# A change to a kernel

A Trainium2 kernel in raw Bass. Each change is traced through the code before it is run; then its result is given, and at the end why.

## The inputs

The reference program's inputs, by name, type and shape:

~~~text
L0_attn_x: float32 [2, 1024, 128]
L0_attn_w_qkv: float32 [384, 128]
L0_attn_w_out: float32 [128, 128]
L0_attn_b_out: float32 [128]
L0_ffn_Wg: float32 [128, 8]
L0_ffn_w1: float32 [128, 512]
L0_ffn_w2: float32 [512, 128]
L1_attn_in_proj_w: float32 [512, 128]
L1_attn_in_proj_b: float32 [512]
L1_attn_conv_w: float32 [256, 1, 4]
L1_attn_conv_b: float32 [256]
L1_attn_x_proj_w: float32 [40, 256]
L1_attn_dt_proj_w: float32 [256, 8]
L1_attn_dt_proj_b: float32 [256]
L1_attn_A_log: float32 [256, 16]
L1_attn_D_param: float32 [256]
L1_attn_out_proj_w: float32 [128, 256]
L1_attn_out_proj_b: float32 [128]
L1_ffn_w_up: float32 [512, 128]
L1_ffn_w_down: float32 [128, 512]
~~~

## The kernel

This version passes the check below. Parts that the changes do not touch are left out, as marked.

~~~python
from contextlib import ExitStack
import concourse.bass as bass
from concourse import mybir
F32 = mybir.dt.float32
BF16 = mybir.dt.bfloat16
ALU = mybir.AluOpType
ACT = mybir.ActivationFunctionType
AX = mybir.AxisListType
P = 128
CH = 512
TPC = CH // P
LN_EPS = 1e-5
RMS_EPS = 1e-8
F32_EPS = 1.1920928955078125e-07
MASKED = -1.0e30
FREE = 2
def macaron_kernel(nc, x_in, w_qkvT, w_outT, b_out, Wg, w1, w2, in_wT, in_b, conv_w, conv_b,
                   xp_wT, dt_wT, dt_b, A_log, D_param, op_wT, op_b, upT, downT, out):
    B, L, D = x_in.shape
    T = B * L
    NT = T // P
    NC = T // CH
    TPB = L // P
    E = Wg.shape[1]
    DFF = w1.shape[1]
    KB = DFF // P
    H, HD, WIN = 16, 8, 64
    JG = 4
    HPG = H // JG
    DI = in_wT.shape[1] // 2
    HV = DI // P
    DC = conv_w.shape[1]
    NS = A_log.shape[1]
    RK = dt_wT.shape[0]
    KS3 = 3 * 2 * NS
    x_src = x_in.rearrange("b (t p) d -> p (b t) d", p=P)
    x_dst = out.rearrange("b (t p) d -> p (b t) d", p=P)
    with ExitStack() as ctx:
        def sb(name, shape, dt=F32):
            return ctx.enter_context(nc.sbuf_tensor(name, shape, dt))
        def sem(name):
            return ctx.enter_context(nc.semaphore(name))
# ... lines 43 to 55 left out
        wx = sb("wx", [P, HV, KS3 + RK])
        wdt = sb("wdt", [P, DI])
        bdt = sb("bdt", [P, HV])
        alog = sb("alog", [P, HV * NS])
        aneg = sb("aneg", [P, HV * NS])
        dpar = sb("dpar", [P, HV])
        wop = sb("wop", [P, HV, P])
        bop = sb("bop", [1, P])
        ident = sb("ident", [P, P])
        identb = sb("identb", [P, P], BF16)
        ones = sb("ones", [P, P])
        mask = sb("mask", [P, NT, P], BF16)
        qmask = sb("qmask", [P, HPG])
        sel = sb("sel", [KS3, 2 * NS, P], BF16)
        diagD = sb("diagD", [P, HV, P])
# ... lines 71 to 82 left out
        xn = sb("xn", [P, CH])
        xT = sb("xT", [P, CH])
        hT = sb("hT", [P, KB, CH])
        hsq = sb("hsq", [P, KB, CH])
# ... lines 87 to 93 left out
        aw = sb("aw", [P, DFF])
        asum = sb("asum", [P, 2])
        thr = sb("thr", [P, 4])
        xw = sb("xw", [P, P // 2 + P])
        qm = sb("qm", [P, HPG, P])
        kT = sb("kT", [P, P // 2 + P])
        va = sb("va", [P, 2, H, HD + 1])
        ssub = sb("ssub", [P, JG, HPG * P])
        pT = sb("pT", [P, 2, HPG * P])
# ... lines 103 to 106 left out
        xb = sb("xb", [P, 2, HV, DC - 1 + CH])
        cacc = sb("cacc", [P, HV, CH])
        u = sb("u", [P, HV, T])
        g = sb("g", [P, HV, T])
        s3 = sb("s3", [KS3, L], BF16)
        hi3 = sb("hi3", [KS3, L], BF16)
        r3 = sb("r3", [KS3, L])
        xd = sb("xd", [P, L])
        delta = sb("delta", [P, HV, L])
        ea = sb("ea", [P, HV, L])
        eb = sb("eb", [P, HV, L])
        du = sb("du", [P, HV, L])
        dBu = sb("dBu", [P, HV, L])
        dA = [sb("dA", [P, HV, L]), ea]
        hst = [sb("hst", [P, HV, L]), eb]
        hC = sb("hC", [P, HV, L])
        Cs = sb("Cs", [P, 2, L])
        bank = [ctx.enter_context(nc.psum_tensor(f"bank{i}", [P, 512], F32)) for i in range(4)]
        bk45 = ctx.enter_context(nc.psum_tensor("bk45", [P, 1024], F32))
        bk67 = ctx.enter_context(nc.psum_tensor("bk67", [P, 1024], F32))
# ... lines 127 to 140 left out
        def layer_norm_semaphores(name, ternary=False):
            return {
                "stats": sem(name + "_stats"),
                "ln_step": sem(name + "_lnstep"),
                "nscale": sem(name + "_nscale") if ternary else None,
                "veps": sem(name + "_veps"),
                "rstd": sem(name + "_rstd"),
                "xn": sem(name + "_xn"),
                "xpose": sem(name + "_xpose"),
            }
# ... lines 151 to 174 left out
        ter1 = Ffn("ter1", True, wup, wdn, ACT.Gelu)
        at = {k: sem("at_" + k) for k in (
            "xw", "xsh", "qkv", "qk", "v", "s", "max", "sub",
            "p", "pt", "pts", "pvg", "pv", "rden", "cx", "cxt", "cxs", "op", "xupd", "ksh")} | layer_norm_semaphores("at")
        m1 = {k: sem("m1_" + k) for k in (
            "xT", "proj", "xb", "cstep", "conv", "u", "g")} | layer_norm_semaphores("m1")
        m2 = {k: sem("m2_" + k) for k in (
            "xp", "s3step", "r3", "xd", "dt", "ea", "eb", "ln", "dstep", "delta",
            "B", "C", "Cs", "mul", "yg", "op", "xupd")}
        dA_done = [sem(f"dA_done{h}") for h in range(HV)]
        scanned = [sem(f"scanned{h}") for h in range(HV)]
        hC_done = [sem(f"hC_done{h}") for h in range(HV)]
        reduced = [sem(f"reduced{h}") for h in range(HV)]
        def xs(tok0, n):
            return x[:, bass.ds(tok0, n)]
        carried = [0]
        def carry_wait_vector():
            carried[0] += 1
            nc.vector.tensor_copy(carrier[:, carried[0]:carried[0] + 1], half[:, 0:1])
        def stepper(eng, s, base):
            count = [0]
            def link(ins):
                count[0] += 1
                ins.then_inc(s, 1)
                eng.wait_ge(s, base + count[0])
            return link
        LN_DVE = {False: 1, True: 4}
# ... lines 202 to 240 left out
        def ffn_vector(dve, f, before, count):
            dve.wait_ge(before, count)
            def gate(c):
                link = stepper(dve, f.gstep, c * 8)
                dve.wait_ge(f.logit, c + 1)
                carry_wait_vector()
                for i in range(TPC):
                    last = nc.vector.max(top[:, i, :], psG[:, i * 8:(i + 1) * 8])
                link(last)
                nc.vector.tensor_tensor(topd[:, :, :], top[:, :, :], top[:, :, 0:1].to_broadcast([P, TPC, 8]),
                                        ALU.subtract).then_inc(f.topd, 1)
                dve.wait_ge(f.tope, c + 1)
                link(nc.vector.tensor_reduce(gz[:, 0, :], tope[:, :, :], AX.X, ALU.add))
                link(nc.vector.reciprocal(gz[:, 1, :], gz[:, 0, :]))
                link(nc.vector.tensor_tensor(g12[:, :, :], tope[:, :, 0:2],
                                             gz[:, 1, :].rearrange("p (i o) -> p i o", o=1).to_broadcast([P, TPC, 2]),
                                             ALU.mult))
                link(nc.vector.tensor_tensor(gz[:, 2, :], g12[:, :, 0], g12[:, :, 1], ALU.add))
                link(nc.vector.tensor_scalar(gz[:, 3, :], gz[:, 2, :], F32_EPS, 2.0, ALU.max, ALU.mult))
                link(nc.vector.reciprocal(gz[:, 4, :], gz[:, 3, :]))
                link(nc.vector.tensor_tensor(gn[:, :, :], g12[:, :, :],
                                             gz[:, 4, :].rearrange("p (i o) -> p i o", o=1).to_broadcast([P, TPC, 2]),
                                             ALU.mult))
                nc.vector.tensor_tensor(gs[:, :], gn[:, :, 0], gn[:, :, 1], ALU.add).then_inc(f.scale, 1)
            def rms(c):
                link = stepper(dve, f.gstep, c * 2)
                dve.wait_ge(f.ssq, c + 1 + FREE)
                nc.vector.tensor_scalar(gz[:, 0, :], psG[:, 0:TPC], 1.0 / DFF, None, ALU.mult).then_inc(f.gsum, 1)
                dve.wait_ge(f.rms, c + 1)
                link(nc.vector.tensor_scalar(gz[:, 2, :], gz[:, 1, :], RMS_EPS, 2.0, ALU.add, ALU.mult))
                link(nc.vector.reciprocal(gs[:, :], gz[:, 2, :]))
            def update(c):
                dve.wait_ge(f.down, c + 1)
                if not f.ternary:
                    dve.wait_ge(f.scale, c + 1)
                for i in range(TPC):
                    at_ = c * CH + i * D
                    last = nc.vector.scalar_tensor_tensor(out=xs(at_, D), in0=psD[:, i * D:(i + 1) * D],
                                                          scalar=gs[:, i:i + 1], in1=xs(at_, D),
                                                          op0=ALU.mult, op1=ALU.add)
                last.then_inc(f.xupd, 1)
            side = rms if f.ternary else gate
            t_ = f.ternary
            ln_stats(dve, f.ln, 0, 0, TPC, t_)
            ln_apply(dve, f.ln, 0, 0, TPC, t_)
            ln_stats(dve, f.ln, 1, CH, TPC, t_)
            with dve.Fori(0, NC - 2) as c:
                ln_apply(dve, f.ln, c + 1, c * CH + CH, TPC, t_)
                ln_stats(dve, f.ln, c + 2, c * CH + 2 * CH, TPC, t_)
                side(c)
                update(c)
            ln_apply(dve, f.ln, NC - 1, (NC - 1) * CH, TPC, t_)
            for c in range(NC - 2, NC):
                side(c)
                update(c)
        def ffn_pool(pool, f):
            def squares(c):
                for k in range(KB):
                    pool.wait_ge(f.h, c * KB + k + 1)
                    if not isinstance(c, int) or c > 0:
                        pool.wait_ge(f.ssq, c + FREE)
                    nc.gpsimd.tensor_tensor(hsq[:, k, :], hT[:, k, :], hT[:, k, :], ALU.mult).then_inc(f.hsq, 1)
            def root(c):
                pool.wait_ge(f.gsum, c + 1)
                nc.gpsimd.tensor_tensor(gz[:, 1, :], gz[:, 0, :], half[:, 0:TPC], ALU.pow).then_inc(f.rms, 1)
            ln_pool(pool, f.ln, 0, TPC, f.ternary)
            ln_pool(pool, f.ln, 1, TPC, f.ternary)
            with pool.Fori(0, NC - 2) as c:
                if f.ternary:
                    squares(c)
                ln_pool(pool, f.ln, c + 2, TPC, f.ternary)
                if f.ternary:
                    root(c)
            if f.ternary:
                for c in range(NC - 2, NC):
                    squares(c)
                    root(c)
# ... lines 318 to 372 left out
            def gate(c):
                act.wait_ge(f.topd, c + 1 + FREE)
                nc.scalar.activation(tope[:, :, :], topd[:, :, :], ACT.Exp).then_inc(f.tope, 1)
# ... lines 376 to 417 left out
                nc.vector.tensor_tensor(xs(t * D, D), psP, xs(t * D, D), ALU.add).then_inc(at["xupd"], 1)
# ... lines 419 to 432 left out
        def attn_pool(pool):
            with pool.Fori(0, NT) as t:
                ln_pool(pool, at, t, 1, False)
# ... lines 436 to 589 left out
        CPB = L // CH
        PROJ = 2 * HV
# ... lines 592 to 641 left out
            def chunk(c, r, last):
                if r > 0:
                    act.wait_ge(m1["xb"], c * HV + FREE)
                    for h in range(HV):
                        i = nc.scalar.copy(xb[:, r, h, 0:DC - 1], xb[:, r - 1, h, CH:CH + DC - 1])
                for h in range(HV):
                    act.wait_ge(m1["proj"], c * PROJ + h + 1)
                    nc.scalar.activation(xb[:, r, h, DC - 1:], bank[h][:, :], ACT.Identity,
                                         bias=bin_[:, h:h + 1]).then_inc(m1["xb"], 1)
                act.wait_ge(m1["proj"], (c + 1) * PROJ)
                for h in range(HV):
                    i = nc.scalar.activation(g[:, h, bass.ds(c * CH, CH)], bank[HV + h][:, :], ACT.Silu,
                                             bias=bin_[:, HV + h:HV + h + 1])
                i.then_inc(m1["g"], 1)
                if not last:
                    copy_xT(act, m1["xpose"], m1["xT"], m1["proj"], (c + 1) * PROJ, c + 1)
                act.wait_ge(m1["conv"], c + 1)
                for h in range(HV):
                    i = nc.scalar.activation(u[:, h, bass.ds(c * CH, CH)], cacc[:, h, :], ACT.Silu)
                i.then_inc(m1["u"], 1)
# ... lines 662 to 668 left out
        def ssm2_vector(dve):
            with dve.Fori(0, B) as b:
                link = stepper(dve, m2["s3step"], b * 3)
                dve.wait_ge(m2["xd"], b + 1)
                link(nc.vector.tensor_tensor(r3[:, :], bk45[0:KS3, :], hi3[:, :], ALU.subtract))
                nc.vector.tensor_copy(s3[2 * NS:4 * NS, :], r3[2 * NS:4 * NS, :])
                link(nc.vector.tensor_copy(hi3[4 * NS:KS3, :], r3[4 * NS:KS3, :]))
                link(nc.vector.tensor_tensor(s3[4 * NS:KS3, :], r3[4 * NS:KS3, :], hi3[4 * NS:KS3, :], ALU.subtract))
                nc.vector.tensor_copy(s3[0:2 * NS, :], hi3[0:2 * NS, :]).then_inc(m2["r3"], 1)
                link = stepper(dve, m2["dstep"], b * 5)
                dve.wait_ge(m2["ea"], b + 1)
                for h in range(HV):
                    for r in range(CPB):
                        last = nc.vector.tensor_scalar(delta[:, h, r * CH:(r + 1) * CH], bank[h * CPB + r][:, :],
                                                       bdt[:, h:h + 1], 0.0, ALU.add, ALU.max)
                link(last)
                dve.wait_ge(m2["eb"], b + 1)
                link(nc.vector.tensor_scalar(ea[:, :, :], eb[:, :, :], 1.0, -1.0, ALU.add, ALU.add))
                dve.wait_ge(m2["ln"], b + 1)
                link(nc.vector.tensor_tensor(delta[:, :, :], delta[:, :, :], du[:, :, :], ALU.add))
                link(nc.vector.tensor_tensor(eb[:, :, :], eb[:, :, :], ea[:, :, :], ALU.subtract))
                link(nc.vector.tensor_tensor(delta[:, :, :], delta[:, :, :], eb[:, :, :], ALU.add))
                nc.vector.tensor_tensor(du[:, :, :], delta[:, :, :], u[:, :, bass.ds(b * L, L)],
                                        ALU.mult).then_inc(m2["delta"], 1)
                dve.wait_ge(m2["delta"], b + 1)
                carry_wait_vector()
                with dve.Fori(0, NS // 2) as pair:
                    for q in range(2):
                        k = b * NS + pair * 2 + q
                        dve.wait_ge(m2["B"], k + 1)
                        for h in range(HV):
                            dve.wait_ge(scanned[h], k + FREE)
                            nc.vector.tensor_tensor(dBu[:, h, :], bk45[:, :], du[:, h, :], ALU.mult
                                                    ).then_inc(m2["mul"], 1)
                        for h in range(HV):
                            dve.wait_ge(m2["mul"], k * HV + h + 1 + FREE)
                            dve.wait_ge(dA_done[h], k + 1)
                            dve.wait_ge(hC_done[h], k - 1 + FREE)
                            nc.vector.tensor_tensor_scan(hst[q][:, h, :], dA[q][:, h, :], dBu[:, h, :], 0.0,
                                                         ALU.mult, ALU.add).then_inc(scanned[h], 1)
                for h in range(HV):
                    dve.wait_ge(reduced[h], (b + 1) * NS + FREE)
                    for r in range(CPB):
                        last = nc.vector.tensor_tensor(hC[:, h, r * CH:(r + 1) * CH], bank[h * CPB + r][:, :],
                                                       g[:, h, bass.ds(b * L + r * CH, CH)], ALU.mult)
                last.then_inc(m2["yg"], 1)
                dve.wait_ge(m2["op"], b + 1)
                nc.vector.tensor_tensor(xs(b * L, L), bk45[:, :], xs(b * L, L), ALU.add).then_inc(m2["xupd"], 1)
        def ssm2_pool(pool):
            with pool.Fori(0, B) as b:
                with pool.Fori(0, NS // 2) as pair:
                    for q in range(2):
                        k = b * NS + pair * 2 + q
                        pool.wait_ge(m2["Cs"], k + 1 + FREE)
                        for h in range(HV):
                            pool.wait_ge(scanned[h], k + 1 + FREE)
                            pool.wait_ge(reduced[h], k + FREE)
                            nc.gpsimd.tensor_tensor(hC[:, h, :], hst[q][:, h, :], Cs[:, q, :], ALU.mult
                                                    ).then_inc(hC_done[h], 1)
        def ssm2_tensor(pe):
            pe.wait_ge(m1["u"], NC + FREE)
            with pe.Fori(0, B) as b:
                pe.wait_ge(m2["xupd"], b + FREE)
                for r in range(CPB):
                    for h in range(HV):
                        last = nc.tensor.matmul(bk45[0:KS3 + RK, r * CH:(r + 1) * CH], wx[:, h, :],
                                                u[:, h, bass.ds(b * L + r * CH, CH)], start=(h == 0), stop=(h == HV - 1))
                last.then_inc(m2["xp"], 1)
                pe.wait_ge(m2["xd"], b + 1)
                for h in range(HV):
                    for r in range(CPB):
                        last = nc.tensor.matmul(bank[h * CPB + r][:, :], wdt[KS3:KS3 + RK, h * P:(h + 1) * P],
                                                xd[KS3:KS3 + RK, r * CH:(r + 1) * CH], start=True, stop=True)
                last.then_inc(m2["dt"], 1)
                pe.wait_ge(m2["r3"], b + 1)
                pe.wait_ge(m2["delta"], b + 1)
                for h in range(HV):
                    for r in range(CPB):
                        nc.tensor.matmul(bank[h * CPB + r][:, :], diagD[:, h, :], u[:, h, bass.ds(b * L + r * CH, CH)],
                                         start=True, stop=False, skip_group_check=True)
                def spread_B(n):
                    k = b * NS + n
                    pe.wait_ge(m2["mul"], k * HV + FREE)
                    for r in range(CPB):
                        last = nc.tensor.matmul(bk45[:, r * CH:(r + 1) * CH], sel[:, n, :], s3[:, r * CH:(r + 1) * CH],
                                                start=True, stop=True)
                    last.then_inc(m2["B"], 1)
                def spread_C(n):
                    k = b * NS + n
                    pe.wait_ge(m2["Cs"], k + FREE)
                    for r in range(CPB):
                        last = nc.tensor.matmul(bk67[:, r * CH:(r + 1) * CH], sel[:, n + NS, :],
                                                s3[:, r * CH:(r + 1) * CH], start=True, stop=True)
                    last.then_inc(m2["C"], 1)
                def reduce(n, h):
                    pe.wait_ge(hC_done[h], b * NS + n + 1 + FREE)
                    for r in range(CPB):
                        last = nc.tensor.matmul(bank[h * CPB + r][:, :], ident[:, :], hC[:, h, r * CH:(r + 1) * CH],
                                                start=False, stop=True, skip_group_check=True)
                    last.then_inc(reduced[h], 1)
                for n in range(2):
                    spread_B(n)
                    spread_C(n)
                with pe.Fori(2, NS) as n:
                    reduce(n - 2, 0)
                    spread_B(n)
                    reduce(n - 2, 1)
                    spread_C(n)
                for n in range(NS - 2, NS):
                    for h in range(HV):
                        reduce(n, h)
                pe.wait_ge(m2["yg"], b + 1)
                for t in range(TPB):
                    o = bk45[:, t * P:(t + 1) * P]
                    nc.tensor.matmul(o, ones[0:1, :], bop[0:1, :], start=True, stop=False)
                    for h in range(HV):
                        last = nc.tensor.matmul(o, hC[:, h, t * P:(t + 1) * P], wop[:, h, :],
                                                start=False, stop=(h == HV - 1))
                last.then_inc(m2["op"], 1)
        def ssm2_scalar(act):
            nc.scalar.preload_act_table_set("natural_log_exp_and_others")
            with act.Fori(0, B) as b:
                act.wait_ge(m2["xp"], b + 1)
                nc.scalar.copy(hi3[:, :], bk45[0:KS3, :])
                nc.scalar.copy(xd[KS3:KS3 + RK, :], bk45[KS3:KS3 + RK, :]).then_inc(m2["xd"], 1)
                act.wait_ge(m2["dt"], b + 1)
                for h in range(HV):
                    for r in range(CPB):
                        last = nc.scalar.activation(ea[:, h, r * CH:(r + 1) * CH], bank[h * CPB + r][:, :], ACT.Abs,
                                                    bias=bdt[:, h:h + 1])
                last.then_inc(m2["ea"], 1)
                act.wait_ge(m2["ea"], b + 1)
                nc.scalar.activation(eb[:, :, :], ea[:, :, :], ACT.Exp, scale=-1.0).then_inc(m2["eb"], 1)
                act.wait_ge(m2["eb"], b + 1)
                nc.scalar.activation(du[:, :, :], eb[:, :, :], ACT.Ln, bias=1.0).then_inc(m2["ln"], 1)
                act.wait_ge(m2["delta"], b + 1)
                with act.Fori(0, NS // 2) as pair:
                    for q in range(2):
                        n = pair * 2 + q
                        k = b * NS + n
                        for h in range(HV):
                            act.wait_ge(scanned[h], k - 1 + FREE)
                            nc.scalar.activation(dA[q][:, h, :], delta[:, h, :], ACT.Exp,
                                                 scale=aneg[:, bass.ds(n + h * NS, 1)]).then_inc(dA_done[h], 1)
                        act.wait_ge(m2["C"], k + 1)
                        for h in range(HV):
                            act.wait_ge(hC_done[h], k - 1 + FREE)
                        nc.scalar.copy(Cs[:, q, :], bk67[:, :]).then_inc(m2["Cs"], 1)
# ... lines 817 to 834 left out
        credited = [m1["xb"], m1["u"], m1["g"], m2["xupd"], m2["mul"], m2["Cs"]] + scanned + hC_done + reduced
# ... lines 836 to 840 left out
        loads = [
# ... lines 842 to 845 left out
            (wdt[KS3:KS3 + RK, :], dt_wT), (bdt[:, :], dt_b),
# ... lines 847 to 856 left out
        def _(sp):
# ... lines 858 to 864 left out
            for c in range(NC):
# ... lines 866 to 870 left out
        def _(pool):
            link = stepper(pool, set_pool_step, 0)
            def select(t, op, fill, base, pattern, mult):
                link(nc.gpsimd.affine_select(out=t, in_=t, compare_op=op, fill=fill, base=base, pattern=pattern,
                                             channel_multiplier=mult))
# ... lines 876 to 903 left out
            link(nc.gpsimd.memset(sel[:, :, :], 0.0))
            for r in range(2):
                select(sel[:, :, :], ALU.not_equal, 1.0, -2 * NS * r, [[-1, 2 * NS], [0, P]], 1)
            nc.gpsimd.affine_select(out=sel[:, :, :], in_=sel[:, :, :], compare_op=ALU.not_equal, fill=1.0,
                                    base=-4 * NS, pattern=[[-1, 2 * NS], [0, P]],
# ... lines 909 to 931 left out
        def _(dve):
            dve.wait_ge(set_pool, 1)
            ffn_vector(dve, moe0, x_inp, 16 * NC)
            weights_vector(dve)
            attn_vector(dve)
            ffn_vector(dve, moe1, at["xupd"], NT)
            ffn_vector(dve, ter0, moe1.xupd, NC + FREE)
            ssm1_vector(dve)
            ssm2_vector(dve)
            ffn_vector(dve, ter1, m2["xupd"], B + FREE)
# ... lines 942 to 958 left out
def kernel(**inputs):
# ... lines 960 to 963 left out
    def turned(name):
        return _np.ascontiguousarray(_np.asarray(inputs[name]).T)
    def plain(name):
        return _np.ascontiguousarray(inputs[name])
    def columns(name):
        return _np.ascontiguousarray(_np.asarray(inputs[name]).reshape(-1, P).T)
    conv = plain("L1_attn_conv_w")
    ins = [
# ... lines 972 to 976 left out
        ("dt_b", columns("L1_attn_dt_proj_b")), ("A_log", plain("L1_attn_A_log")), ("D_param", columns("L1_attn_D_param")),
# ... lines 978 to 982 left out
    args = [nc.dram_tensor(f"in_{n}_dram", a.shape, _mybir.dt.from_np(a.dtype), kind="ExternalInput").ap()
            for n, a in ins]
    x0 = ins[0][1]
    args.append(nc.dram_tensor("out_dram", x0.shape, _mybir.dt.from_np(x0.dtype), kind="ExternalOutput").ap())
# ... lines 987 to 990 left out
~~~

## The check

Each version is built for the chip and then run in the instruction-level simulator with its race detector on. The run must end, and the outputs must be finite and agree with the reference within bounds. A version can fail by a data race, a semaphore race, a deadlock, NaN or inf, wrong values, a read of memory that it has not written, or a refusal by the build. The simulator fills memory that was never written with NaN and refuses most reads of bytes that still belong to an earlier tile.

## Change 1, to the kernel above

~~~diff
--- before.py
+++ after.py
@@ -55,7 +55,6 @@
         cb = sb("cb", [P, HV])
         wx = sb("wx", [P, HV, KS3 + RK])
         wdt = sb("wdt", [P, DI])
-        bdt = sb("bdt", [P, HV])
         alog = sb("alog", [P, HV * NS])
         aneg = sb("aneg", [P, HV * NS])
         dpar = sb("dpar", [P, HV])
@@ -64,9 +63,8 @@
         ident = sb("ident", [P, P])
         identb = sb("identb", [P, P], BF16)
         ones = sb("ones", [P, P])
-        mask = sb("mask", [P, NT, P], BF16)
         qmask = sb("qmask", [P, HPG])
-        sel = sb("sel", [KS3, 2 * NS, P], BF16)
+        sel = sb("sel", [KS3, NS, P], BF16)
         diagD = sb("diagD", [P, HV, P])
         half = sb("half", [P, H])
         lneps = sb("lneps", [P, TPC])
@@ -80,10 +78,22 @@
         sd = sb("sd", [P, TPC])
         rr = sb("rr", [P, TPC])
         nscale = sb("nscale", [P, TPC])
-        xn = sb("xn", [P, CH])
-        xT = sb("xT", [P, CH])
-        hT = sb("hT", [P, KB, CH])
-        hsq = sb("hsq", [P, KB, CH])
+        xnT = sb("xnT", [P, 2 * CH])
+        xn, xT = xnT[:, 0:CH], xnT[:, CH:2 * CH]
+        crep = sb("crep", [P, NS, L])
+        shared = crep[:, :, :].rearrange("p n l -> p (n l)")
+        def home(at, *dims):
+            size = 1
+            for d in dims:
+                size *= d
+            names = "abcd"[:len(dims)]
+            flat = shared[:, at:at + size]
+            if len(dims) == 1:
+                return flat
+            return flat.rearrange(f"p ({' '.join(names)}) -> p {' '.join(names)}", **dict(zip(names, dims)))
+        hT = home(0, KB, CH)
+        hsq = home(2048, KB, CH)
+        aw = home(4096, DFF)
         top = sb("top", [P, TPC, 8])
         topd = sb("topd", [P, TPC, 8])
         tope = sb("tope", [P, TPC, 8])
@@ -91,37 +101,37 @@
         g12 = sb("g12", [P, TPC, 2])
         gn = sb("gn", [P, TPC, 2])
         gs = sb("gs", [P, TPC])
-        aw = sb("aw", [P, DFF])
         asum = sb("asum", [P, 2])
         thr = sb("thr", [P, 4])
-        xw = sb("xw", [P, P // 2 + P])
-        qm = sb("qm", [P, HPG, P])
-        kT = sb("kT", [P, P // 2 + P])
-        va = sb("va", [P, 2, H, HD + 1])
-        ssub = sb("ssub", [P, JG, HPG * P])
-        pT = sb("pT", [P, 2, HPG * P])
+        xw = home(10768, P // 2 + P)
+        qm = home(10960, HPG, P)
+        kT = home(11472, P // 2 + P)
+        va = home(11664, 2, H, HD + 1)
+        mask = home(12240, NT * P // 2).bitcast(BF16).rearrange("p (t k) -> p t k", t=NT)
+        ssub = home(4608, JG, HPG * P)
+        pT = home(6656, 2, HPG * P)
         smax = sb("smax", [P, H])
         rden = sb("rden", [P, H])
         cx = sb("cx", [P, H, HD])
         cxT = sb("cxT", [P, P])
-        xb = sb("xb", [P, 2, HV, DC - 1 + CH])
-        cacc = sb("cacc", [P, HV, CH])
+        xb = home(7680, 2, HV, DC - 1 + CH)
+        cacc = home(9744, HV, CH)
         u = sb("u", [P, HV, T])
         g = sb("g", [P, HV, T])
-        s3 = sb("s3", [KS3, L], BF16)
-        hi3 = sb("hi3", [KS3, L], BF16)
-        r3 = sb("r3", [KS3, L])
-        xd = sb("xd", [P, L])
-        delta = sb("delta", [P, HV, L])
-        ea = sb("ea", [P, HV, L])
-        eb = sb("eb", [P, HV, L])
-        du = sb("du", [P, HV, L])
-        dBu = sb("dBu", [P, HV, L])
-        dA = [sb("dA", [P, HV, L]), ea]
-        hst = [sb("hst", [P, HV, L]), eb]
-        hC = sb("hC", [P, HV, L])
-        Cs = sb("Cs", [P, 2, L])
-        bank = [ctx.enter_context(nc.psum_tensor(f"bank{i}", [P, 512], F32)) for i in range(4)]
+        s3 = [sb(f"s3{b}", [KS3, L], BF16) for b in range(2)]
+        delta = sb("delta", [P, B * HV, L])
+        du = [sb(f"du{i}", [P, L]) for i in range(2)]
+        dBu = [sb(f"dBu{i}", [P, L]) for i in range(3)]
+        hst = [sb(f"hst{i}", [P, L]) for i in range(3)]
+        hC = [sb(f"hC{i}", [P, L]) for i in range(4)]
+        ysb = sb("ysb", [P, L])
+        bc = [dBu[1][0:KS3, :], dBu[2][0:KS3, :]]
+        r3 = xnT[0:4 * NS, :]
+        xd = ysb
+        c_dram = nc.dram_tensor("c_rows", [B, NS, L], F32, kind="Internal")
+        bk01 = ctx.enter_context(nc.psum_tensor("bk01", [P, 1024], F32))
+        bk23 = ctx.enter_context(nc.psum_tensor("bk23", [P, 1024], F32))
+        bank = [bk01[:, 0:512], bk01[:, 512:1024], bk23[:, 0:512], bk23[:, 512:1024]]
         bk45 = ctx.enter_context(nc.psum_tensor("bk45", [P, 1024], F32))
         bk67 = ctx.enter_context(nc.psum_tensor("bk67", [P, 1024], F32))
         psT, psD = bk45[:, 0:512], bk45[:, 512:1024]
@@ -179,12 +189,8 @@
         m1 = {k: sem("m1_" + k) for k in (
             "xT", "proj", "xb", "cstep", "conv", "u", "g")} | layer_norm_semaphores("m1")
         m2 = {k: sem("m2_" + k) for k in (
-            "xp", "s3step", "r3", "xd", "dt", "ea", "eb", "ln", "dstep", "delta",
-            "B", "C", "Cs", "mul", "yg", "op", "xupd")}
-        dA_done = [sem(f"dA_done{h}") for h in range(HV)]
-        scanned = [sem(f"scanned{h}") for h in range(HV)]
-        hC_done = [sem(f"hC_done{h}") for h in range(HV)]
-        reduced = [sem(f"reduced{h}") for h in range(HV)]
+            "xp", "xd", "bc", "hi", "rest", "mid", "s3", "c_out", "c_rep", "dt", "abs", "e", "w", "ln",
+            "t", "s", "delta", "du", "B", "dBu", "dA", "scan", "hC", "open", "sum", "y", "yg", "op", "xupd")}
         def xs(tok0, n):
             return x[:, bass.ds(tok0, n)]
         carried = [0]
@@ -666,154 +672,198 @@
                     chunk(b * CPB + r, r, False)
             for r in range(CPB):
                 chunk((B - 1) * CPB + r, r, r == CPB - 1)
+        UNITS = [(b, h) for b in range(B) for h in range(HV)]
+        STEPS = len(UNITS) * NS
+        z_of = [bk01, bk23]
+        dA = [bk45, bk67]
+        ring = hst + hC + dBu
         def ssm2_vector(dve):
-            with dve.Fori(0, B) as b:
-                link = stepper(dve, m2["s3step"], b * 3)
-                dve.wait_ge(m2["xd"], b + 1)
-                link(nc.vector.tensor_tensor(r3[:, :], bk45[0:KS3, :], hi3[:, :], ALU.subtract))
-                nc.vector.tensor_copy(s3[2 * NS:4 * NS, :], r3[2 * NS:4 * NS, :])
-                link(nc.vector.tensor_copy(hi3[4 * NS:KS3, :], r3[4 * NS:KS3, :]))
-                link(nc.vector.tensor_tensor(s3[4 * NS:KS3, :], r3[4 * NS:KS3, :], hi3[4 * NS:KS3, :], ALU.subtract))
-                nc.vector.tensor_copy(s3[0:2 * NS, :], hi3[0:2 * NS, :]).then_inc(m2["r3"], 1)
-                link = stepper(dve, m2["dstep"], b * 5)
-                dve.wait_ge(m2["ea"], b + 1)
-                for h in range(HV):
-                    for r in range(CPB):
-                        last = nc.vector.tensor_scalar(delta[:, h, r * CH:(r + 1) * CH], bank[h * CPB + r][:, :],
-                                                       bdt[:, h:h + 1], 0.0, ALU.add, ALU.max)
-                link(last)
-                dve.wait_ge(m2["eb"], b + 1)
-                link(nc.vector.tensor_scalar(ea[:, :, :], eb[:, :, :], 1.0, -1.0, ALU.add, ALU.add))
-                dve.wait_ge(m2["ln"], b + 1)
-                link(nc.vector.tensor_tensor(delta[:, :, :], delta[:, :, :], du[:, :, :], ALU.add))
-                link(nc.vector.tensor_tensor(eb[:, :, :], eb[:, :, :], ea[:, :, :], ALU.subtract))
-                link(nc.vector.tensor_tensor(delta[:, :, :], delta[:, :, :], eb[:, :, :], ALU.add))
-                nc.vector.tensor_tensor(du[:, :, :], delta[:, :, :], u[:, :, bass.ds(b * L, L)],
-                                        ALU.mult).then_inc(m2["delta"], 1)
-                dve.wait_ge(m2["delta"], b + 1)
-                carry_wait_vector()
-                with dve.Fori(0, NS // 2) as pair:
-                    for q in range(2):
-                        k = b * NS + pair * 2 + q
-                        dve.wait_ge(m2["B"], k + 1)
-                        for h in range(HV):
-                            dve.wait_ge(scanned[h], k + FREE)
-                            nc.vector.tensor_tensor(dBu[:, h, :], bk45[:, :], du[:, h, :], ALU.mult
-                                                    ).then_inc(m2["mul"], 1)
-                        for h in range(HV):
-                            dve.wait_ge(m2["mul"], k * HV + h + 1 + FREE)
-                            dve.wait_ge(dA_done[h], k + 1)
-                            dve.wait_ge(hC_done[h], k - 1 + FREE)
-                            nc.vector.tensor_tensor_scan(hst[q][:, h, :], dA[q][:, h, :], dBu[:, h, :], 0.0,
-                                                         ALU.mult, ALU.add).then_inc(scanned[h], 1)
-                for h in range(HV):
-                    dve.wait_ge(reduced[h], (b + 1) * NS + FREE)
-                    for r in range(CPB):
-                        last = nc.vector.tensor_tensor(hC[:, h, r * CH:(r + 1) * CH], bank[h * CPB + r][:, :],
-                                                       g[:, h, bass.ds(b * L + r * CH, CH)], ALU.mult)
-                last.then_inc(m2["yg"], 1)
+            for i, (b, h) in enumerate(UNITS):
+                e, w, ln, t = ring[4 * (i % 2)], ring[4 * (i % 2) + 1], ring[4 * (i % 2) + 2], ring[4 * (i % 2) + 3]
+                dve.wait_ge(m2["w"], i + 1)
+                nc.vector.scalar_tensor_tensor(out=t[:, :], in0=w[:, :], scalar=1.0, in1=e[:, :],
+                                               op0=ALU.subtract, op1=ALU.subtract).then_inc(m2["t"], 1)
+                dve.wait_ge(m2["t"], i + 1)
+                nc.vector.scalar_tensor_tensor(out=t[:, :], in0=z_of[i % 2][:, :], scalar=0.0, in1=t[:, :],
+                                               op0=ALU.max, op1=ALU.subtract).then_inc(m2["s"], 1)
+                dve.wait_ge(m2["s"], i + 1)
+                dve.wait_ge(m2["ln"], i + 1)
+                nc.vector.tensor_tensor(delta[:, i, :], t[:, :], ln[:, :], ALU.add).then_inc(m2["delta"], 1)
+            def spread_times_du(k):
+                dve.wait_ge(m2["B"], k + 1)
+                dve.wait_ge(m2["du"], k // NS + 1)
+                if k < 3:
+                    dve.wait_ge(m2["c_out"], 16 * B)
+                    dve.wait_ge(m2["mid"], B)
+                    dve.wait_ge(m2["rest"], B)
+                if k >= 3:
+                    dve.wait_ge(m2["scan"], k - 2)
+                nc.vector.tensor_tensor(dBu[k % 3][:, :], bk23[:, :], du[k // NS % 2][:, :], ALU.mult
+                                        ).then_inc(m2["dBu"], 1)
+            spread_times_du(0)
+            for k in range(STEPS):
+                if k + 1 < STEPS:
+                    spread_times_du(k + 1)
+                dve.wait_ge(m2["dBu"], k + 1)
+                dve.wait_ge(m2["dA"], k + 1)
+                if k >= 3:
+                    dve.wait_ge(m2["hC"], k - 2)
+                nc.vector.tensor_tensor_scan(hst[k % 3][:, :], dA[k % 2][:, :], dBu[k % 3][:, :], 0.0,
+                                             ALU.mult, ALU.add).then_inc(m2["scan"], 1)
+            dve.wait_ge(m2["sum"], STEPS)
+            last_b, last_h = UNITS[-1]
+            nc.vector.tensor_tensor(g[:, last_h, last_b * L:(last_b + 1) * L], bk01[:, :],
+                                    g[:, last_h, last_b * L:(last_b + 1) * L], ALU.mult).then_inc(m2["yg"], 1)
+            for b in range(B):
                 dve.wait_ge(m2["op"], b + 1)
-                nc.vector.tensor_tensor(xs(b * L, L), bk45[:, :], xs(b * L, L), ALU.add).then_inc(m2["xupd"], 1)
+                nc.vector.tensor_tensor(xs(b * L, L), dA[b][:, :], xs(b * L, L), ALU.add).then_inc(m2["xupd"], 1)
         def ssm2_pool(pool):
-            with pool.Fori(0, B) as b:
-                with pool.Fori(0, NS // 2) as pair:
-                    for q in range(2):
-                        k = b * NS + pair * 2 + q
-                        pool.wait_ge(m2["Cs"], k + 1 + FREE)
-                        for h in range(HV):
-                            pool.wait_ge(scanned[h], k + 1 + FREE)
-                            pool.wait_ge(reduced[h], k + FREE)
-                            nc.gpsimd.tensor_tensor(hC[:, h, :], hst[q][:, h, :], Cs[:, q, :], ALU.mult
-                                                    ).then_inc(hC_done[h], 1)
+            for b in range(B):
+                pool.wait_ge(m2["bc"], b + 1)
+                pool.wait_ge(m2["hi"], b + 1)
+                nc.gpsimd.tensor_tensor(r3[:, :], bc[b][0:4 * NS, :], s3[b][0:4 * NS, :], ALU.subtract
+                                        ).then_inc(m2["rest"], 1)
+                pool.wait_ge(m2["rest"], b + 1)
+                nc.gpsimd.tensor_copy(s3[b][0:4 * NS, :], r3[:, :]).then_inc(m2["mid"], 1)
+                pool.wait_ge(m2["mid"], b + 1)
+                nc.gpsimd.tensor_tensor(s3[b][0:2 * NS, :], r3[0:2 * NS, :], s3[b][0:2 * NS, :], ALU.subtract
+                                        ).then_inc(m2["s3"], 1)
+            def delta_u(i):
+                b, h = UNITS[i]
+                pool.wait_ge(m2["delta"], i + 1)
+                if i >= 2:
+                    pool.wait_ge(m2["dBu"], (i - 1) * NS)
+                nc.gpsimd.tensor_tensor(du[i % 2][:, :], delta[:, i, :], u[:, h, b * L:(b + 1) * L], ALU.mult
+                                        ).then_inc(m2["du"], 1)
+            delta_u(0)
+            delta_u(1)
+            def gate(i):
+                b, h = UNITS[i]
+                pool.wait_ge(m2["y"], i + 1)
+                nc.gpsimd.tensor_tensor(g[:, h, b * L:(b + 1) * L], ysb[:, :], g[:, h, b * L:(b + 1) * L], ALU.mult
+                                        ).then_inc(m2["yg"], 1)
+            for k in range(STEPS):
+                i, n = k // NS, k % NS
+                pool.wait_ge(m2["scan"], k + 1)
+                pool.wait_ge(m2["c_rep"], 16 * (UNITS[i][0] * NS + n + 1))
+                if k >= 4:
+                    pool.wait_ge(m2["sum"], k - 3)
+                nc.gpsimd.tensor_tensor(hC[k % 4][:, :], hst[k % 3][:, :], crep[:, n, :], ALU.mult
+                                        ).then_inc(m2["hC"], 1)
+                if i > 0 and n == 3:
+                    gate(i - 1)
+                if 0 < i < len(UNITS) - 1 and n == 6:
+                    delta_u(i + 1)
         def ssm2_tensor(pe):
             pe.wait_ge(m1["u"], NC + FREE)
-            with pe.Fori(0, B) as b:
-                pe.wait_ge(m2["xupd"], b + FREE)
+            for b in range(B):
                 for r in range(CPB):
                     for h in range(HV):
-                        last = nc.tensor.matmul(bk45[0:KS3 + RK, r * CH:(r + 1) * CH], wx[:, h, :],
-                                                u[:, h, bass.ds(b * L + r * CH, CH)], start=(h == 0), stop=(h == HV - 1))
+                        last = nc.tensor.matmul(dA[b][0:KS3 + RK, r * CH:(r + 1) * CH], wx[:, h, :],
+                                                u[:, h, b * L + r * CH:b * L + (r + 1) * CH],
+                                                start=(h == 0), stop=(h == HV - 1))
                 last.then_inc(m2["xp"], 1)
+            for i, (b, h) in enumerate(UNITS):
                 pe.wait_ge(m2["xd"], b + 1)
-                for h in range(HV):
-                    for r in range(CPB):
-                        last = nc.tensor.matmul(bank[h * CPB + r][:, :], wdt[KS3:KS3 + RK, h * P:(h + 1) * P],
-                                                xd[KS3:KS3 + RK, r * CH:(r + 1) * CH], start=True, stop=True)
+                if i >= 2:
+                    pe.wait_ge(m2["s"], i - 1)
+                    pe.wait_ge(m2["abs"], i - 1)
+                for r in range(CPB):
+                    last = nc.tensor.matmul(z_of[i % 2][:, r * CH:(r + 1) * CH],
+                                            wdt[KS3:KS3 + RK + 1, h * P:(h + 1) * P],
+                                            xd[KS3:KS3 + RK + 1, r * CH:(r + 1) * CH], start=True, stop=True)
                 last.then_inc(m2["dt"], 1)
-                pe.wait_ge(m2["r3"], b + 1)
-                pe.wait_ge(m2["delta"], b + 1)
-                for h in range(HV):
-                    for r in range(CPB):
-                        nc.tensor.matmul(bank[h * CPB + r][:, :], diagD[:, h, :], u[:, h, bass.ds(b * L + r * CH, CH)],
-                                         start=True, stop=False, skip_group_check=True)
-                def spread_B(n):
-                    k = b * NS + n
-                    pe.wait_ge(m2["mul"], k * HV + FREE)
-                    for r in range(CPB):
-                        last = nc.tensor.matmul(bk45[:, r * CH:(r + 1) * CH], sel[:, n, :], s3[:, r * CH:(r + 1) * CH],
-                                                start=True, stop=True)
-                    last.then_inc(m2["B"], 1)
-                def spread_C(n):
-                    k = b * NS + n
-                    pe.wait_ge(m2["Cs"], k + FREE)
-                    for r in range(CPB):
-                        last = nc.tensor.matmul(bk67[:, r * CH:(r + 1) * CH], sel[:, n + NS, :],
-                                                s3[:, r * CH:(r + 1) * CH], start=True, stop=True)
-                    last.then_inc(m2["C"], 1)
-                def reduce(n, h):
-                    pe.wait_ge(hC_done[h], b * NS + n + 1 + FREE)
-                    for r in range(CPB):
-                        last = nc.tensor.matmul(bank[h * CPB + r][:, :], ident[:, :], hC[:, h, r * CH:(r + 1) * CH],
-                                                start=False, stop=True, skip_group_check=True)
-                    last.then_inc(reduced[h], 1)
-                for n in range(2):
-                    spread_B(n)
-                    spread_C(n)
-                with pe.Fori(2, NS) as n:
-                    reduce(n - 2, 0)
-                    spread_B(n)
-                    reduce(n - 2, 1)
-                    spread_C(n)
-                for n in range(NS - 2, NS):
-                    for h in range(HV):
-                        reduce(n, h)
-                pe.wait_ge(m2["yg"], b + 1)
+            def spread_B(k):
+                b = UNITS[k // NS][0]
+                if k == 0:
+                    pe.wait_ge(m2["s"], len(UNITS))
+                    pe.wait_ge(m2["abs"], len(UNITS))
+                else:
+                    pe.wait_ge(m2["dBu"], k)
+                pe.wait_ge(m2["s3"], b + 1)
+                for r in range(CPB):
+                    last = nc.tensor.matmul(bk23[:, r * CH:(r + 1) * CH], sel[:, k % NS, :],
+                                            s3[b][:, r * CH:(r + 1) * CH], start=True, stop=True)
+                last.then_inc(m2["B"], 1)
+            def open_sum(i):
+                b, h = UNITS[i]
+                if i > 0:
+                    pe.wait_ge(m2["y"], i)
+                for r in range(CPB):
+                    nc.tensor.matmul(bk01[:, r * CH:(r + 1) * CH], diagD[:, h, :],
+                                     u[:, h, b * L + r * CH:b * L + (r + 1) * CH],
+                                     start=True, stop=False, skip_group_check=True)
+            def add_state(k):
+                pe.wait_ge(m2["hC"], k + 1)
+                for r in range(CPB):
+                    last = nc.tensor.matmul(bk01[:, r * CH:(r + 1) * CH], ident[:, :], hC[k % 4][:, r * CH:(r + 1) * CH],
+                                            start=False, stop=(k % NS == NS - 1), skip_group_check=True)
+                last.then_inc(m2["sum"], 1)
+            LAG = 2
+            for k in range(STEPS):
+                spread_B(k)
+                i, n = k // NS, k % NS
+                if n < LAG:
+                    if i > 0:
+                        add_state(k - LAG)
+                elif n == LAG + 1:
+                    open_sum(i)
+                    add_state(k - LAG - 1)
+                    add_state(k - LAG)
+                elif n > LAG + 1:
+                    add_state(k - LAG)
+            for k in range(STEPS - LAG, STEPS):
+                add_state(k)
+            for b in range(B):
+                if b == 0:
+                    pe.wait_ge(m2["scan"], STEPS)
+                pe.wait_ge(m2["yg"], (b + 1) * HV)
                 for t in range(TPB):
-                    o = bk45[:, t * P:(t + 1) * P]
+                    o = dA[b][:, t * P:(t + 1) * P]
                     nc.tensor.matmul(o, ones[0:1, :], bop[0:1, :], start=True, stop=False)
                     for h in range(HV):
-                        last = nc.tensor.matmul(o, hC[:, h, t * P:(t + 1) * P], wop[:, h, :],
+                        last = nc.tensor.matmul(o, g[:, h, b * L + t * P:b * L + (t + 1) * P], wop[:, h, :],
                                                 start=False, stop=(h == HV - 1))
                 last.then_inc(m2["op"], 1)
         def ssm2_scalar(act):
             nc.scalar.preload_act_table_set("natural_log_exp_and_others")
-            with act.Fori(0, B) as b:
+            for b in range(B):
                 act.wait_ge(m2["xp"], b + 1)
-                nc.scalar.copy(hi3[:, :], bk45[0:KS3, :])
-                nc.scalar.copy(xd[KS3:KS3 + RK, :], bk45[KS3:KS3 + RK, :]).then_inc(m2["xd"], 1)
-                act.wait_ge(m2["dt"], b + 1)
+                if b > 0:
+                    act.wait_ge(m2["dt"], HV * b)
+                nc.scalar.copy(xd[KS3:KS3 + RK, :], dA[b][KS3:KS3 + RK, :]).then_inc(m2["xd"], 1)
+                nc.scalar.copy(bc[b][:, :], dA[b][0:KS3, :]).then_inc(m2["bc"], 1)
+                nc.scalar.copy(s3[b][:, :], dA[b][0:KS3, :]).then_inc(m2["hi"], 1)
                 for h in range(HV):
-                    for r in range(CPB):
-                        last = nc.scalar.activation(ea[:, h, r * CH:(r + 1) * CH], bank[h * CPB + r][:, :], ACT.Abs,
-                                                    bias=bdt[:, h:h + 1])
-                last.then_inc(m2["ea"], 1)
-                act.wait_ge(m2["ea"], b + 1)
-                nc.scalar.activation(eb[:, :, :], ea[:, :, :], ACT.Exp, scale=-1.0).then_inc(m2["eb"], 1)
-                act.wait_ge(m2["eb"], b + 1)
-                nc.scalar.activation(du[:, :, :], eb[:, :, :], ACT.Ln, bias=1.0).then_inc(m2["ln"], 1)
-                act.wait_ge(m2["delta"], b + 1)
-                with act.Fori(0, NS // 2) as pair:
-                    for q in range(2):
-                        n = pair * 2 + q
-                        k = b * NS + n
-                        for h in range(HV):
-                            act.wait_ge(scanned[h], k - 1 + FREE)
-                            nc.scalar.activation(dA[q][:, h, :], delta[:, h, :], ACT.Exp,
-                                                 scale=aneg[:, bass.ds(n + h * NS, 1)]).then_inc(dA_done[h], 1)
-                        act.wait_ge(m2["C"], k + 1)
-                        for h in range(HV):
-                            act.wait_ge(hC_done[h], k - 1 + FREE)
-                        nc.scalar.copy(Cs[:, q, :], bk67[:, :]).then_inc(m2["Cs"], 1)
+                    i = b * HV + h
+                    e, w, ln = ring[4 * (i % 2)], ring[4 * (i % 2) + 1], ring[4 * (i % 2) + 2]
+                    act.wait_ge(m2["dt"], i + 1)
+                    if i >= 2:
+                        act.wait_ge(m2["delta"], i - 1)
+                    nc.scalar.activation(e[:, :], z_of[i % 2][:, :], ACT.Abs).then_inc(m2["abs"], 1)
+                    act.wait_ge(m2["abs"], i + 1)
+                    nc.scalar.activation(e[:, :], e[:, :], ACT.Exp, scale=-1.0).then_inc(m2["e"], 1)
+                    act.wait_ge(m2["e"], i + 1)
+                    nc.scalar.activation(w[:, :], e[:, :], ACT.Identity, bias=1.0).then_inc(m2["w"], 1)
+                    nc.scalar.activation(ln[:, :], e[:, :], ACT.Ln, bias=1.0).then_inc(m2["ln"], 1)
+            def take_sum(i):
+                act.wait_ge(m2["sum"], NS * (i + 1))
+                if i > 0:
+                    act.wait_ge(m2["yg"], i)
+                nc.scalar.copy(ysb[:, :], bk01[:, :]).then_inc(m2["y"], 1)
+            for k in range(STEPS):
+                i, n = k // NS, k % NS
+                h = UNITS[i][1]
+                act.wait_ge(m2["delta"], i + 1)
+                if k >= 2:
+                    act.wait_ge(m2["scan"], k - 1)
+                else:
+                    act.wait_ge(m2["bc"], B)
+                    act.wait_ge(m2["hi"], B)
+                nc.scalar.activation(dA[k % 2][:, :], delta[:, i, :], ACT.Exp,
+                                     scale=aneg[:, h * NS + n:h * NS + n + 1]).then_inc(m2["dA"], 1)
+                if i > 0 and n == 2:
+                    take_sum(i - 1)
         def weights_vector(dve):
             dve.wait_ge(w_in, 16 * len(loads))
             link = stepper(dve, set_dve_step, 0)
@@ -832,7 +882,7 @@
                                                     op0=ALU.is_lt, op1=ALU.subtract))
                 last = nc.vector.tensor_scalar(w, w, -1.0, None, ALU.mult)
             last.then_inc(set_dve, 1)
-        credited = [m1["xb"], m1["u"], m1["g"], m2["xupd"], m2["mul"], m2["Cs"]] + scanned + hC_done + reduced
+        credited = [m1["xb"], m1["u"], m1["g"]]
         for f in (moe0, moe1, ter0, ter1):
             credited += [f.xupd, f.ssq if f.ternary else f.topd]
         first_loads = [
@@ -843,7 +893,7 @@
             (wup[:, :], upT), (wdn[:, :, :], downT.rearrange("(k p) n -> p k n", p=P)),
             (win[:, :], in_wT), (bin_[:, :], in_b),
             (cw[:, :, :], conv_w.rearrange("(h p) k -> p h k", p=P)), (cb[:, :], conv_b),
-            (wdt[KS3:KS3 + RK, :], dt_wT), (bdt[:, :], dt_b),
+            (wdt[KS3:KS3 + RK, :], dt_wT), (wdt[KS3 + RK:KS3 + RK + 1, :], dt_b.rearrange("(o n) -> o n", o=1)),
             (alog[:, :].rearrange("p (h n) -> p h n", h=HV), A_log.rearrange("(h p) n -> p h n", p=P)),
             (dpar[:, :], D_param),
             (wop[:, :, :], op_wT.rearrange("(h p) n -> p h n", p=P)), (bop[:, :], op_b.rearrange("(o n) -> o n", o=1)),
@@ -862,6 +912,14 @@
                 sp.dma_start(dst, src).then_inc(w_in, 16)
             for s in credited:
                 sp.sem_inc(s, FREE)
+            for b in range(B):
+                sp.wait_ge(m2["bc"], b + 1)
+                sp.dma_start(c_dram[b], bc[b][NS:2 * NS, :]).then_inc(m2["c_out"], 16)
+                sp.wait_ge(m2["c_out"], 16 * (b + 1))
+                for n in range(NS):
+                    if b > 0:
+                        sp.wait_ge(m2["hC"], (b * HV - 1) * NS + n + 1)
+                    sp.dma_start(crep[:, n, :], c_dram[b, n:n + 1, :].to_broadcast([P, L])).then_inc(m2["c_rep"], 16)
             for c in range(NC):
                 sp.wait_ge(ter1.xupd, c + 1 + FREE)
                 sp.dma_start(x_dst[:, c * TPC:(c + 1) * TPC, :],
@@ -901,11 +959,12 @@
             nc.gpsimd.memset(va[:, :, :, :], 1.0).then_inc(set_attn, 1)
             attn_pool(pool)
             link(nc.gpsimd.memset(xb[:, :, :, :], 0.0))
+            link(nc.gpsimd.memset(xd[:, :], 1.0))
             link(nc.gpsimd.memset(sel[:, :, :], 0.0))
             for r in range(2):
-                select(sel[:, :, :], ALU.not_equal, 1.0, -2 * NS * r, [[-1, 2 * NS], [0, P]], 1)
+                select(sel[:, :, :], ALU.not_equal, 1.0, -2 * NS * r, [[-1, NS], [0, P]], 1)
             nc.gpsimd.affine_select(out=sel[:, :, :], in_=sel[:, :, :], compare_op=ALU.not_equal, fill=1.0,
-                                    base=-4 * NS, pattern=[[-1, 2 * NS], [0, P]],
+                                    base=-4 * NS, pattern=[[-1, NS], [0, P]],
                                     channel_multiplier=1).then_inc(set_ssm, 1)
             ffn_pool(pool, moe1)
             ffn_pool(pool, ter0)
@@ -938,7 +997,7 @@
             ffn_vector(dve, ter0, moe1.xupd, NC + FREE)
             ssm1_vector(dve)
             ssm2_vector(dve)
-            ffn_vector(dve, ter1, m2["xupd"], B + FREE)
+            ffn_vector(dve, ter1, m2["xupd"], B)
         @block.tensor
         def _(pe):
             pe.wait_ge(w_moe, 16 * len(first_loads))
@@ -974,7 +1033,7 @@
         ("w2", plain("L0_ffn_w2")), ("in_wT", turned("L1_attn_in_proj_w")), ("in_b", columns("L1_attn_in_proj_b")),
         ("conv_w", conv.reshape(conv.shape[0], conv.shape[2])), ("conv_b", columns("L1_attn_conv_b")),
         ("xp_wT", turned("L1_attn_x_proj_w")), ("dt_wT", turned("L1_attn_dt_proj_w")),
-        ("dt_b", columns("L1_attn_dt_proj_b")), ("A_log", plain("L1_attn_A_log")), ("D_param", columns("L1_attn_D_param")),
+        ("dt_b", plain("L1_attn_dt_proj_b")), ("A_log", plain("L1_attn_A_log")), ("D_param", columns("L1_attn_D_param")),
         ("op_wT", turned("L1_attn_out_proj_w")), ("op_b", plain("L1_attn_out_proj_b")),
         ("upT", turned("L1_ffn_w_up")), ("downT", turned("L1_ffn_w_down")),
     ]
~~~

### Trace

1. The diff, hunk by hunk.
 - `bdt` and the own buffer of `mask` go; `sel` shrinks to [KS3, NS, P].
 - `xn`, `xT` become halves of `xnT`. `hT`, `hsq`, `aw`, `xw`, `qm`, `kT`, `va`, `mask`, `ssub`, `pT`, `xb`, `cacc` become views of `crep`.
 - `delta`, `du`, `dBu`, `hst`, `hC` get new shapes; `s3` becomes a list of two; `bc`, `r3`, `xd` are aliases; `ysb` and `c_dram` are new; `bank` becomes halves of `bk01`, `bk23`.
 - The `m2` semaphores are renamed; the per-h lists go.
 - All four `ssm2_*` functions are rewritten and unrolled.
 - `credited` shrinks; `dt_b` is loaded as a row of `wdt`; SP gains the C round trip; Pool gains a memset of `xd`; ter1 waits on `m2["xupd"]` at B.

2. Sizes. The shapes fit B=2, L=1024, HV=2, NS=16 and KS3=96, so there are 4 units and STEPS=64. PSUM holds four tensors of 4 KiB per partition, which is the 16 KiB that exists.
 The `crep` views in floats are hT 0..2048, hsq ..4096, aw ..4608, ssub ..6656, pT ..7680, xb up to 9740 (with DC=4), cacc 9744..10768, xw ..10960, qm ..11472, kT ..11664, va ..11952, mask 12240..13264. None overlaps another, and all lie below 16384. Only the C rows overlay them.

3. Can a `crep` DMA overwrite a live view? SP waits `m2["bc"]`, which follows `xp`. PE issues `xp` after `pe.wait_ge(m1["u"], NC + FREE)`, when ACT has read the last `cacc`. Attention and ter0 precede that. ter1 writes `hT` only after `xupd` reaches B, which follows the last `hC`. The views are safe.

4. Bias row: does `xd` hold 1.0 in partition 104 (if RK=8)? `link(nc.gpsimd.memset(xd[:, :], 1.0))` fills it, and ACT's copy covers only KS3:KS3+RK. `wdt` row KS3+RK gets `dt_b`. The matmul starts at partition 96, as before. `take_sum(0)` overwrites `ysb` only after sum 16, long after the dt matmuls of the four units. Closed.

5. Softplus values. e = exp(-|z|) and w = 1+e, so t = (w-1)-e. Then max(z,0)-t+ln(w) is the corrected softplus. Each of these DVE instructions, and the scan, has one PSUM input at most. `sel` picks rows n, 32+n and 64+n, holding low, middle and high parts of B. The numbers hold.

6. Deadlock in the set-up. ACT at b=1 waits dt 2; PE units 0 and 1 need only xd 1. PE unit 2 needs xd 2, s 1 and abs 1, and each comes from unit 0's work or ACT's b=1 copies. ACT unit 2 needs delta 1. It moves.

7. Deadlock in the main loop. At k=0, `dBu` needs B 1, which needs s 4 and s3 1. At k=16, PE adds state 14, then at k=17 state 15, so sum is 16. ACT at k=18 runs `take_sum(0)`. PE at k=19 waits y 1, opens unit 1 and adds states 16 and 17. Pool at k=19 needs sum 16, then runs `gate(0)`. Pool at k=20 needs sum 17, which PE's k=19 supplies. `delta_u(2)` at k=22 waits dBu 16, long met, and du 3 is needed only at k=32. At the end sum reaches 64, and yg is 3 from Pool plus 1 from DVE. No cycle appears.

8. PSUM reuse. `spread_B(k)` waits dBu k, so `bk23` is read out. `open_sum(i)` waits y i, so `bk01` is copied out first. The final projection into `bk45`, `bk67` waits scan 64. Bank use is ordered.

9. Same-engine reuse. Pool writes `r3` for b=1 after waiting only `bc` and `hi`, while b=0's last subtract reads `r3`. DVE's `spread_times_du(0)` writes `dBu[0]`, which is `ring[7]`, the `t` of unit 3 that the preceding delta add reads; no wait in between reaches delta 4. Both are write-after-read on one engine with the same start partition. The Trainium skill calls the VectorE queue strict FIFO and describes a pipe flush between its ops, and its measured stale cases are read-after-write. These remain a doubt rather than a finding.

10. C round trip, first half. `c_dram[b]` is written from `bc[b][NS:2 * NS, :]`, and SP waits `c_out` at 16*(b+1) before reading it back. Only one such DMA is in flight at a time. DVE waits c_out 32 before it reuses `dBu[1]` and `dBu[2]`. This half is ordered.

11. C round trip, second half. For b=0 the loop issues 16 DMAs, `sp.dma_start(crep[:, n, :], ...).then_inc(m2["c_rep"], 16)`, with no wait between them, all on one semaphore. Reuse for b=1 is guarded: at n=0 it waits hC 17, which covers k=16, the last reader of row 0.
 On the reading side, Pool waits `pool.wait_ge(m2["c_rep"], 16 * (UNITS[i][0] * NS + n + 1))`: 16 at k=0, 32 at k=1, 256 at k=15.

12. Does c_rep 16 mean that row 0 has landed? The DMA page of the Trainium skill says that a DMA's 16 increments come from engines finishing independently, that completion is not FIFO per issuing engine, and that two in-flight DMAs sharing a semaphore can satisfy an earlier DMA's count. Here 12 increments of row 0 and 4 of row 1 make 16, and the first `hC` product reads an incomplete row 0. Only 256 settles all of b=0. For b=1, SP's waits are on `hC`, so several of its DMAs can also be in flight: at k=32 the wait for 272 can be met by mixed increments of b=1's rows 0 and 1.
 Could another wait close it? Before that product Pool's other waits are `scan` and `sum`, and neither shows more of `c_rep` than Pool has already waited for. The printed load waits `16 * len(loads)`, `16 * len(first_loads)` and `16 * NC` take the full total, so they do not have this form.

13. Weighing. Space, arithmetic, PSUM and progress hold on the printed lines. The partial waits on `c_rep` can be met by increments of different DMAs, on every run that has 16 of them in flight; that is a semaphore race in form. The unordered read of `crep` is its consequence, so a data race is the second forecast, and the same-engine reuse of step 9 adds to it. A pass would need the simulator to treat one queue's DMAs as completing in order. The forecast is a semaphore race at `m2["c_rep"]`.

Verdict before the run: it fails with a semaphore race (chance of passing: 27 in 100).

### Result

The version failed with a data race.

~~~text
RaceCondition: Single-core race (core 0)
WRITE(xnT) without proper synchronization with prior op READ(xnT) which is Pool instruction #131, but this WRITE is only synchronized with Pool instructions through #130.
Prior Instruction I-390 :  PL TensorTensor wait:S[m2_mid]>=1 out=[dt.bfloat16@s30_set:[[1024, 32], [1, 1024]]] in=[dt.float32@xnT_set:[[1024, 32], [1, 1024]], dt.bfloat16@s30_set:[[1024, 32], [1, 1024]]] op=AluOpType.subtract  update:S[m2_s3]++1
Current Instruction I-393 :  PL TensorTensor wait:S[m2_hi]>=2 out=[dt.float32@xnT_set:[[1024, 64], [1, 1024]]] in=[dt.float32@dBu2_set:[[1024, 64], [1, 1024]], dt.bfloat16@s31_set:[[1024, 64], [1, 1024]]] op=AluOpType.subtract  update:S[m2_rest]++1
~~~

## Trying a fix

Step 9 has it: #131 is I-390, b=0's last subtract reading `xnT`; I-393 rewrites it as `r3`, synchronized through #130 only. Pool must wait `m2["s3"]`. Step 9's `dBu[0]` reuse needs `m2["delta"]` at 4, and step 12's `c_rep` race needs full-batch waits.

~~~diff
--- before.py
+++ after.py
@@ -701,4 +701,5 @@
                 nc.vector.tensor_tensor(dBu[k % 3][:, :], bk23[:, :], du[k // NS % 2][:, :], ALU.mult
                                         ).then_inc(m2["dBu"], 1)
+            dve.wait_ge(m2["delta"], len(UNITS))
             spread_times_du(0)
             for k in range(STEPS):
@@ -722,4 +723,6 @@
                 pool.wait_ge(m2["bc"], b + 1)
                 pool.wait_ge(m2["hi"], b + 1)
+                if b > 0:
+                    pool.wait_ge(m2["s3"], b)
                 nc.gpsimd.tensor_tensor(r3[:, :], bc[b][0:4 * NS, :], s3[b][0:4 * NS, :], ALU.subtract
                                         ).then_inc(m2["rest"], 1)
@@ -746,5 +749,5 @@
                 i, n = k // NS, k % NS
                 pool.wait_ge(m2["scan"], k + 1)
-                pool.wait_ge(m2["c_rep"], 16 * (UNITS[i][0] * NS + n + 1))
+                pool.wait_ge(m2["c_rep"], 16 * NS * (UNITS[i][0] + 1))
                 if k >= 4:
                     pool.wait_ge(m2["sum"], k - 3)
~~~

`m2["s3"]` at 1 puts the old read of `r3` before its rewrite, and `m2["delta"]` at 4 does so for `dBu[0]`. The waits for 256 and 512 on `c_rep` count whole batches; the second batch starts only behind products that waited for 256, and its last row needs hC 32, which Pool supplies before k=32. No deadlock follows. Left-out lines and a fault hidden behind the first remain the risk, but a pass is likely. Chance of passing: 82 in 100.

The patched version passed the check.

The run confirms that the three added orders together satisfy the check; the patched version was not run on a chip. The `s3` wait cures the reported fault; no run tested the `delta` or `c_rep` hunk alone. The `c_rep` wait gives up the overlap of the first products with the later row DMAs. "needs full-batch waits" is too strong: a semaphore per row would also do if enough semaphores were free, as a separate `r3` buffer would for "must wait" if there were space for it.

## Why change 1 failed

The deciding rule comes from the message: between two Pool compute instructions, a write after a read needs a wait or an explicit drain that covers the read. Before the change, DVE did this split, and `link` made it wait on `s3step` after its last read of `r3`; the rewrite for Pool kept no such wait.

For this pair the chip is probably unharmed (not run). Both operands start at partition 0, so each shared partition belongs to the same Q7 core, and the Trainium skill's GPSIMD page says that a core starts the next instruction when it finishes its share.

The trace in hindsight. Step 9 found the exact pair: "Pool writes `r3` for b=1 after waiting only `bc` and `hi`". It then set it aside with VectorE's FIFO and flush, though the pair is on Pool, and gave no ground for the race detector to accept queue order for a write after a read. The code itself waits on its own counts between dependent Pool instructions (`rest`, `mid`), and nothing waits on `s3` there.

Step 13 also ranked wrongly. Pool issues the b=1 `r3` write before any `c_rep` wait, so this pair is met first. Its condition for a pass was incomplete: it named only the order of one queue's DMAs, while this pair fails whatever that order is.

Step 9's DVE doubt, `dBu[0]` being unit 3's `t`, counts correctly; no run shows it as a failure. Step 12's `c_rep` fault remains sound by the DMA page and would matter on a chip, but no run shows it either. The patched version closes it: its waits for 256 and 512 count whole batches, and the second batch's increments are ordered after the first batch's through `hC`.

To carry over. When a change unrolls work over a scratch buffer shared between batches, check that a wait or an explicit drain orders the next batch's first write after the previous batch's last read, directly or through a later instruction, even when both run on one engine. In this run the race detector did not accept the Pool queue's order for that pair.
